# A change to a kernel

A Trainium2 kernel in Tile for eight cores. Each change is traced through the code before it is run; then its result is given, and at the end why.

## The inputs

From the reference program:

~~~python
kernel_name = 'mk_seq_preln_d1_jaxref_r4_62671c'
~~~

The reference program's inputs, by name, type and shape, before any split over the cores:

~~~text
L0_attn_x: bfloat16 [16, 512, 256]
L0_attn_A_log: bfloat16 [256, 16]
L0_attn_D_param: bfloat16 [256]
L0_attn_W_x: bfloat16 [96, 256]
L0_attn_W_dt: bfloat16 [256, 64]
L0_attn_b_dt: bfloat16 [256]
L0_ffn_sim_matrix: bfloat16 [256, 16]
L0_ffn_gates: bfloat16 [16]
L0_ffn_q_proj: bfloat16 [16, 256, 64]
L0_ffn_k_proj: bfloat16 [16, 256, 64]
L0_ffn_v_proj: bfloat16 [16, 256, 64]
L0_ffn_o_proj: bfloat16 [16, 64, 256]
~~~

## The kernel

This version passes the check below. Lines that stand in the diff are not repeated here, as marked.

~~~python
from concourse import mybir
import concourse.bass as bass
F = mybir.ActivationFunctionType
ALU = mybir.AluOpType
AX = mybir.AxisListType
BF = mybir.dt.bfloat16
F16 = mybir.dt.float16
F32 = mybir.dt.float32
U32 = mybir.dt.uint32
EPS = 1e-5
NS, L, D = 2, 512, 256
NT = NS * L // 128
NE, HD = 16, 64
NST = 16
def input_shard_spec():
    return {"L0_attn_x": (("core_a", "core_b", "hbm"), None, None)}
def kernel(tc, ins, outs):
    nc = tc.nc
    v, act, pe, gp = nc.vector, nc.scalar, nc.tensor, nc.gpsimd
    x_in = ins["L0_attn_x"]
    out = outs[0]
# ... lines 22 to 46 stand in the diff
        nc.scalar.dma_start(out=alog[:], in_=ins["L0_attn_A_log"].rearrange("(k p) n -> p k n", p=128))
        dpar = cst.tile([128, 2], BF, name="dpar")
        nc.scalar.dma_start(out=dpar[:], in_=ins["L0_attn_D_param"].rearrange("(k p) -> p k", p=128))
        sim = cst.tile([128, 2, NE], BF, name="sim")
        nc.scalar.dma_start(out=sim[:], in_=ins["L0_ffn_sim_matrix"].rearrange("(k p) e -> p k e", p=128))
# ... lines 52 to 69 stand in the diff
        iota = cst.tile([128, NE], F32, name="iota")
        gp.iota(iota[:], pattern=[[1, NE]], base=0, channel_multiplier=0, allow_small_or_imprecise_dtypes=True)
        nhalf = cst.tile([128, 16], F32, name="nhalf")
# ... lines 73 to 332 stand in the diff
~~~

## The check

Each version is built for the chip and then run in the instruction-level simulator with its race detector on. The run must end, and the outputs must be finite and agree with the reference within bounds. A version can fail by a data race, a semaphore race, a deadlock, NaN or inf, wrong values, a read of memory that it has not written, or a refusal by the build. The simulator fills memory that was never written with NaN and refuses most reads of bytes that still belong to an earlier tile. Tile gives a tile its slot at its first write; tiles of one tag take their slots in the order in which the code first writes them, while other ready work may be reordered; a deadlock over slots is found when the kernel is built.

## Change 1, to the kernel above

~~~diff
--- before.py
+++ after.py
@@ -22,25 +22,29 @@
     from contextlib import ExitStack
     with ExitStack() as ctx:
         cst = ctx.enter_context(tc.sbuf_pool(name="cst", bufs=1))
-        big = ctx.enter_context(tc.sbuf_pool(name="big", bufs=3))
+        shr = ctx.enter_context(tc.sbuf_pool(name="shr", bufs=1))
         big2 = ctx.enter_context(tc.sbuf_pool(name="big2", bufs=2))
         wk = ctx.enter_context(tc.sbuf_pool(name="wk", bufs=2))
         sm = ctx.enter_context(tc.sbuf_pool(name="sm", bufs=4))
         ps_b = ctx.enter_context(tc.psum_pool(name="ps_b", bufs=2))
-        ps_y = ctx.enter_context(tc.psum_pool(name="ps_y", bufs=1))
+        ps_y = ctx.enter_context(tc.psum_pool(name="ps_y", bufs=2))
         ps_p = ctx.enter_context(tc.psum_pool(name="ps_p", bufs=2))
-        ps_m = ctx.enter_context(tc.psum_pool(name="ps_m", bufs=3))
+        ps_m = ctx.enter_context(tc.psum_pool(name="ps_m", bufs=2))
         dram = ctx.enter_context(tc.tile_pool(name="dr", bufs=1, space=bass.MemoryType.DRAM))
         def bank(pool, name, dt=F32):
             n = 512 if dt == F32 else 1024
             return pool.tile([128, n], dt, name=name)
+        H16 = F16
         xs = cst.tile([128, NT, D], BF, name="xs")
-        for s in range(NS):
-            nc.sync.dma_start(out=xs[:, 4 * s:4 * s + 4, :], in_=x_in[s].rearrange("(j p) d -> p j d", p=128))
+        xv = x_in.rearrange("s (j p) d -> p j s d", p=128)
+        xsv = xs[:].rearrange("p (j s) d -> p j s d", s=2)
+        nc.sync.dma_start(out=xsv[:, 0], in_=xv[:, 0])
         wx_s = cst.tile([96, D], BF, name="wx_s")
         nc.scalar.dma_start(out=wx_s[:], in_=ins["L0_attn_W_x"][:, :])
         wdt_s = cst.tile([128, 2, 64], BF, name="wdt_s")
         nc.scalar.dma_start(out=wdt_s[:], in_=ins["L0_attn_W_dt"].rearrange("(k p) r -> p k r", p=128))
+        for j in range(1, 4):
+            nc.sync.dma_start(out=xsv[:, j], in_=xv[:, j])
         wdtT = cst.tile([65, D], BF, name="wdtT")
         nc.scalar.dma_start(out=wdtT[64:65, :], in_=ins["L0_attn_b_dt"][:].unsqueeze(0))
         alog = cst.tile([128, 2, NST], BF, name="alog")
@@ -52,18 +56,22 @@
         gat = cst.tile([128, NE], BF, name="gat")
         nc.scalar.dma_start(out=gat[:], in_=ins["L0_ffn_gates"][:].partition_broadcast(128))
         wall = cst.tile([128, 2, 3072], BF, name="wall")
-        for k in range(2):
-            dst = wall[:, k, 0:2048].rearrange("p (e s d) -> p e s d", e=NE, s=2)
-            nc.sync.dma_start(out=dst[:, :, 0, :], in_=ins["L0_ffn_q_proj"][:, k * 128:(k + 1) * 128, :].rearrange("e c d -> c e d"))
-            nc.sync.dma_start(out=dst[:, :, 1, :], in_=ins["L0_ffn_k_proj"][:, k * 128:(k + 1) * 128, :].rearrange("e c d -> c e d"))
-            dv = wall[:, k, 2048:3072].rearrange("p (e d) -> p e d", e=NE)
-            nc.sync.dma_start(out=dv, in_=ins["L0_ffn_v_proj"][:, k * 128:(k + 1) * 128, :].rearrange("e c d -> c e d"))
         wo = cst.tile([128, 8, D], BF, name="wo")
-        nc.sync.dma_start(out=wo[:], in_=ins["L0_ffn_o_proj"].rearrange("(g two) d c -> (two d) g c", two=2))
-        ones = cst.tile([128, 128], BF, name="ones")
+        def load_big():
+            for k in range(2):
+                dst = wall[:, k, 0:2048].rearrange("p (e s d) -> p e s d", e=NE, s=2)
+                cs = slice(k * 128, (k + 1) * 128)
+                nc.sync.dma_start(out=dst[:, :, 0, :], in_=ins["L0_ffn_q_proj"][:, cs, :].rearrange("e c d -> c e d"))
+                nc.sync.dma_start(out=dst[:, :, 1, :], in_=ins["L0_ffn_k_proj"][:, cs, :].rearrange("e c d -> c e d"))
+                dv = wall[:, k, 2048:3072].rearrange("p (e d) -> p e d", e=NE)
+                nc.sync.dma_start(out=dv, in_=ins["L0_ffn_v_proj"][:, cs, :].rearrange("e c d -> c e d"))
+            nc.sync.dma_start(out=wo[:], in_=ins["L0_ffn_o_proj"].rearrange("(g two) d c -> (two d) g c", two=2))
+        ones = cst.tile([128, 128], H16, name="ones")
         v.memset(ones[:], 1.0)
-        ident = cst.tile([128, 128], BF, name="ident")
+        identb = cst.tile([128, 128], BF, name="identb")
+        ident = cst.tile([128, 128], H16, name="ident")
         gp.affine_select(out=ident[:], in_=ones[:], pattern=[[-1, 128]], compare_op=ALU.is_equal, fill=0.0, base=0, channel_multiplier=1)
+        v.tensor_copy(identb[:], ident[:])
         cmask = cst.tile([128, 128], BF, name="cmask")
         gp.memset(cmask[:], 0.0)
         gp.affine_select(out=cmask[:], in_=cmask[:], pattern=[[-1, 128]], compare_op=ALU.is_ge, fill=-1e30, base=0, channel_multiplier=1)
@@ -73,260 +81,311 @@
         v.memset(nhalf[:], -0.5)
         phalf = cst.tile([128, 16], F32, name="phalf")
         v.memset(phalf[:], 0.5)
+        dlT = cst.tile([65, NS * L], H16, name="dlT")
+        gp.memset(dlT[64:65, :], 1.0)
         wxT = cst.tile([128, 2, 96], BF, name="wxT")
         pt = bank(ps_m, "misc", BF)
         for k in range(2):
-            pe.transpose(pt[:, k * 128:k * 128 + 96], wx_s[:, k * 128:(k + 1) * 128], ident[0:96, 0:96])
-        for k in range(2):
-            act.copy(wxT[:, k, :], pt[:, k * 128:k * 128 + 96])
+            pe.transpose(pt[:, k * 128:k * 128 + 96], wx_s[:, k * 128:(k + 1) * 128], identb[0:96, 0:96])
+        act.copy(wxT[:], pt[:, 0:256].rearrange("p (k c) -> p k c", k=2)[:, :, 0:96])
         pt = bank(ps_m, "misc", BF)
         for k in range(2):
-            pe.transpose(pt[0:64, k * 128:(k + 1) * 128], wdt_s[:, k, :], ident[:])
+            pe.transpose(pt[0:64, k * 128:(k + 1) * 128], wdt_s[:, k, :], identb[:])
         act.copy(wdtT[0:64, :], pt[0:64, 0:256])
-        diagD = cst.tile([128, 2, 128], BF, name="diagD")
-        for k in range(2):
-            v.tensor_scalar(diagD[:, k, :], ident[:], dpar[:, k:k + 1], None, ALU.mult)
         st = cst.tile([128, NT, 6], F32, name="st")
         mv = cst.tile([128, NT, 2], F32, name="mv")
         rs = cst.tile([128, NT], F32, name="rs")
-        xn = cst.tile([128, NT, D], BF, name="xn")
-        xnT = cst.tile([128, 2, NS * L], BF, name="xnT")
-        dlT = cst.tile([65, NS * L], BF, name="dlT")
-        v.memset(dlT[64:65, :], 1.0)
-        bcT = cst.tile([96, NS * L], BF, name="bcT")
+        xn = cst.tile([128, NT, D], H16, name="xn")
+        xnT = cst.tile([128, 2, NS * L], H16, name="xnT")
+        bcT = cst.tile([96, NS * L], H16, name="bcT")
         btd = cst.tile([128, NT, NST], F32, name="btd")
         dtT = cst.tile([128, 2, NS * L], F32, name="dtT")
-        u = cst.tile([128, NT, D], BF, name="u")
-        cbt = []
-        cdr = dram.tile([NST, NS * L], BF, name="cdr")
-        for s in range(NS):
-            sl = slice(4 * s, 4 * s + 4)
-            tl = slice(L * s, L * s + L)
-            for i in range(4 * s, 4 * s + 4):
+        u = cst.tile([128, NT, D], H16, name="u")
+        cdr = dram.tile([NST, NS * L], H16, name="cdr")
+        cbs = {}
+        def load_c(j):
+            cb = big2.tile([128, NST, 256], H16, name="cb")
+            d = nc.sync.dma_start(out=cb[:], in_=cdr[:, j * 256:j * 256 + 256].partition_broadcast(128))
+            cbs[j] = cb
+            return d
+        def prologue(i0, i1):
+            n = i1 - i0
+            for i in range(i0, i1):
                 v.bn_stats(st[:, i, :], xs[:, i, :])
                 v.bn_aggr(mv[:, i, :], st[:, i, :])
-            v.tensor_scalar(rs[:, sl], mv[:, sl, 1], EPS, None, ALU.add)
-            gp.tensor_tensor(rs[:, sl], rs[:, sl], nhalf[:, 0:4], ALU.pow)
-            for i in range(4 * s, 4 * s + 4):
+            v.tensor_scalar(rs[:, i0:i1], mv[:, i0:i1, 1], EPS, None, ALU.add)
+            gp.tensor_tensor(rs[:, i0:i1], rs[:, i0:i1], nhalf[:, 0:n], ALU.pow)
+            for i in range(i0, i1):
                 v.tensor_scalar(xn[:, i, :], xs[:, i, :], mv[:, i, 0:1], rs[:, i:i + 1], ALU.subtract, ALU.mult)
-                pt = bank(ps_m, "misc", BF)
+            for q in range(i0, i1, 2):
+                pt = bank(ps_m, "misc", H16)
+                for i in (q, q + 1):
+                    for k in range(2):
+                        pe.transpose(pt[:, k * 256 + (i - q) * 128:k * 256 + (i - q) * 128 + 128], xn[:, i, k * 128:(k + 1) * 128], ident[:])
+                act.copy(xnT[:, :, q * 128:(q + 2) * 128], pt[:, 0:512].rearrange("p (k t) -> p k t", k=2))
+            pp = bank(ps_p, "pp")
+            tl = slice(i0 * 128, i1 * 128)
+            nt = n * 128
+            for k in range(2):
+                pe.matmul(pp[0:96, 0:nt], wxT[:, k, :], xnT[:, k, tl], start=k == 0, stop=k == 1)
+            act.copy(dlT[0:64, tl], pp[0:64, 0:nt])
+            act.copy(bcT[64:96, tl], pp[64:96, 0:nt])
+            nc.sync.dma_start(out=cdr[:, tl], in_=bcT[80:96, tl])
+            pbt = bank(ps_m, "misc")
+            for i in range(i0, i1):
                 for k in range(2):
-                    pe.transpose(pt[:, k * 128:(k + 1) * 128], xn[:, i, k * 128:(k + 1) * 128], ident[:])
-                act.copy(xnT[:, :, i * 128:(i + 1) * 128], pt[:, 0:256].rearrange("p (k t) -> p k t", k=2))
-            pp = bank(ps_p, "pp")
-            for k in range(2):
-                pe.matmul(pp[0:96, :], wxT[:, k, :], xnT[:, k, tl], start=k == 0, stop=k == 1)
-            act.copy(dlT[0:64, tl], pp[0:64, :])
-            act.copy(bcT[64:96, tl], pp[64:96, :])
-            nc.sync.dma_start(out=cdr[:, tl], in_=bcT[80:96, tl])
-            for hh in range(2):
-                cbt.append((L * s + 256 * hh))
-            pbt = bank(ps_m, "misc")
-            for i in range(4 * s, 4 * s + 4):
+                    pe.matmul(pbt[:, (i - i0) * 16:(i - i0) * 16 + 16], xnT[:, k, i * 128:(i + 1) * 128], wxT[:, k, 64:80], start=k == 0, stop=k == 1)
+            act.copy(btd[:, i0:i1, :], pbt[:, 0:n * 16].rearrange("p (j n) -> p j n", n=16))
+            if n == 2:
+                pd = bank(ps_p, "pp")
                 for k in range(2):
-                    pe.matmul(pbt[:, (i % 4) * 16:(i % 4) * 16 + 16], xnT[:, k, i * 128:(i + 1) * 128], wxT[:, k, 64:80], start=k == 0, stop=k == 1)
-            act.copy(btd[:, sl, :], pbt[:, 0:64].rearrange("p (j n) -> p j n", j=4))
-            for k in range(2):
+                    pe.matmul(pd[:, k * 256:k * 256 + 256], wdtT[:, k * 128:(k + 1) * 128], dlT[:, tl], start=True, stop=True)
+                act.activation(dtT[:, :, tl], pd[:].rearrange("p (k t) -> p k t", k=2), F.Softplus)
+            else:
+                for k in range(2):
+                    pd = bank(ps_p, "pp")
+                    pe.matmul(pd[:, 0:nt], wdtT[:, k * 128:(k + 1) * 128], dlT[:, tl], start=True, stop=True)
+                    act.activation(dtT[:, k, tl], pd[:, 0:nt], F.Softplus)
+            for q in range(i0, i1, 2):
                 pd = bank(ps_p, "pp")
-                pe.matmul(pd[:], wdtT[:, k * 128:(k + 1) * 128], dlT[:, tl], start=True, stop=True)
-                act.activation(dtT[:, k, tl], pd[:], F.Softplus)
-            for i2 in range(2):
-                pd = bank(ps_p, "pp")
-                for q in range(2):
-                    i = 4 * s + 2 * i2 + q
-                    pe.matmul(pd[:, q * 256:(q + 1) * 256], dlT[:, i * 128:(i + 1) * 128], wdtT[:, :], start=True, stop=True)
-                dtt = wk.tile([128, 2, D], BF, name="dtt")
+                for i in (q, q + 1):
+                    pe.matmul(pd[:, (i - q) * 256:(i - q + 1) * 256], dlT[:, i * 128:(i + 1) * 128], wdtT[:, :], start=True, stop=True)
+                dtt = wk.tile([128, 2, D], F32, name="dtt", bufs=1)
                 act.activation(dtt[:], pd[:].rearrange("p (q d) -> p q d", q=2), F.Softplus)
-                i0 = 4 * s + 2 * i2
-                v.tensor_tensor(u[:, i0:i0 + 2, :], dtt[:], xn[:, i0:i0 + 2, :], ALU.mult)
+                v.tensor_tensor(u[:, q:q + 2, :], dtt[:], xn[:, q:q + 2, :], ALU.mult)
+        a_t = {}
+        def exps(i0, i1, k, n0, n1):
+            for n in range(n0, n1):
+                dst, off = a_t[i0]
+                if i0 == 0:
+                    act.activation(dst[:, k, :, n, 1:128], dtT[:, k, 0:256].rearrange("p (i t) -> p i t", i=2)[:, :, 1:128], F.Exp, scale=aneg[:, k, n:n + 1])
+                else:
+                    act.activation(dst[:, k, :, n, :], dtT[:, k, i0 * 128:i1 * 128].rearrange("p (i t) -> p i t", i=i1 - i0), F.Exp, scale=aneg[:, k, n:n + 1])
+        prologue(0, 2)
         aneg = cst.tile([128, 2, NST], F32, name="aneg")
         act.activation(aneg[:], alog[:], F.Exp)
         v.tensor_scalar(aneg[:], aneg[:], -1.0, None, ALU.mult)
-        sg = cst.tile([128, NE], F32, name="sg")
-        act.activation(sg[:], gat[:], F.Tanh, scale=0.5)
-        v.tensor_scalar(sg[:], sg[:], 0.5, 0.5, ALU.mult, ALU.add)
-        sq32 = cst.tile([128, 2, NE], F32, name="sq32")
-        v.tensor_tensor(sq32[:], sim[:], sim[:], ALU.mult)
-        ones32 = cst.tile([128, 128], F32, name="ones32")
-        v.memset(ones32[:], 1.0)
-        pn = bank(ps_m, "misc")
+        a0 = shr.tile([128, 2, 2, NST, 128], H16, name="a0", tag="shr")
+        a1 = cst.tile([128, 2, 6, NST, 128], H16, name="a1")
+        for i in range(2):
+            a_t[i] = (a0, i)
+        for i in range(2, NT):
+            a_t[i] = (a1, i - 2)
         for k in range(2):
-            pe.matmul(pn[:, 0:NE], ones32[:], sq32[:, k, :], start=k == 0, stop=k == 1)
-        rinve = cst.tile([128, NE], F32, name="rinve")
-        v.tensor_copy(rinve[:], pn[:, 0:NE])
-        gp.tensor_tensor(rinve[:], rinve[:], phalf[:], ALU.pow)
-        v.tensor_scalar(rinve[:], rinve[:], 1e-12, None, ALU.max)
-        v.reciprocal(rinve[:], rinve[:])
-        a_t = {}
-        def exps(s, j0, nj):
-            ag = big.tile([128, 2, 2, NST, 128], F16, name="ag")
-            for q in range(nj):
-                a_t[(s, j0 + q)] = ag[:, :, q]
-            t0 = L * s + j0 * 128
-            if j0 == 0:
-                gp.memset(ag[:, :, 0, :, 0:1], 0.0)
-            for k in range(2):
-                for n in range(NST):
-                    o = 0
-                    if j0 == 0:
-                        act.activation(ag[:, k, 0, n, 1:128], dtT[:, k, t0 + 1:t0 + 128], F.Exp, scale=aneg[:, k, n:n + 1])
-                        o = 1
-                    if nj > o:
-                        act.activation(ag[:, k, o:nj, n, :], dtT[:, k, t0 + o * 128:t0 + nj * 128].rearrange("p (j t) -> p j t", j=nj - o), F.Exp, scale=aneg[:, k, n:n + 1])
+            gp.memset(a0[:, k, :, :, 0:1], 0.0)
+        d = load_c(0)
+        with tc.issue_after(d.ins):
+            load_big()
+        exps(0, 2, 0, 0, 16)
+        diagD = cst.tile([128, 2, 128], H16, name="diagD")
         ost = cst.tile([128, NT, D], BF, name="ost")
         qT = cst.tile([64, NS * L], BF, name="qT")
         kT = cst.tile([64, NS * L], BF, name="kT")
         vv = cst.tile([128, NT, HD], BF, name="vv")
-        fixs = {}
-        for s in range(NS):
-            for j in range(4):
-                i = 4 * s + j
-                if i == 0:
-                    exps(0, 0, 1)
-                    exps(0, 1, 1)
-                if i % 2 == 0 and i + 2 < NT:
-                    exps((i + 2) // 4, (i + 2) % 4, 2)
-                if i % 2 == 0:
-                    cb = big2.tile([128, NST, 256], BF, name="cb")
-                    nc.sync.dma_start(out=cb[:], in_=cdr[:, i * 128:i * 128 + 256].partition_broadcast(128))
-                dgb = wk.tile([128, NST, 128], BF, name="dgb")
-                gp.affine_select(out=dgb[:], in_=btd[:, i, :].unsqueeze(2).to_broadcast([128, NST, 128]), pattern=[[0, NST], [-1, 128]], compare_op=ALU.is_equal, fill=0.0, base=0, channel_multiplier=1)
-                yp = bank(ps_y, "yp")
-                pe.matmul(yp[:, 0:D], ident[:], xs[:, i, :], start=True, stop=False)
+        kTv = kT[:].rearrange("p (j s t) -> p j s t", s=2, t=128)
+        fixs, dgbs, yps = {}, {}, {}
+        simN = cst.tile([128, 2, NE], H16, name="simN")
+        sg = cst.tile([128, NE], F32, name="sg")
+        def ffn_consts():
+            for k in range(2):
+                v.tensor_scalar(diagD[:, k, :], ident[:], dpar[:, k:k + 1], None, ALU.mult)
+            act.activation(sg[:], gat[:], F.Tanh, scale=0.5)
+            v.tensor_scalar(sg[:], sg[:], 0.5, 0.5, ALU.mult, ALU.add)
+            sq32 = cst.tile([128, 2, NE], F32, name="sq32")
+            v.tensor_tensor(sq32[:], sim[:], sim[:], ALU.mult)
+            ones32 = cst.tile([128, 128], F32, name="ones32")
+            gp.memset(ones32[:], 1.0)
+            pn = bank(ps_m, "misc")
+            for k in range(2):
+                pe.matmul(pn[:, 0:NE], ones32[:], sq32[:, k, :], start=k == 0, stop=k == 1)
+            rinve = cst.tile([128, NE], F32, name="rinve")
+            v.tensor_copy(rinve[:], pn[:, 0:NE])
+            gp.tensor_tensor(rinve[:], rinve[:], phalf[:], ALU.pow)
+            v.tensor_scalar(rinve[:], rinve[:], 1e-12, None, ALU.max)
+            v.reciprocal(rinve[:], rinve[:])
+            for k in range(2):
+                v.tensor_tensor(simN[:, k, :], sim[:, k, :], rinve[:], ALU.mult)
+        def diag(dst, col):
+            gp.affine_select(out=dst, in_=col.unsqueeze(2).to_broadcast([128, NST, 128]), pattern=[[0, NST], [-1, 128]], compare_op=ALU.is_equal, fill=0.0, base=0, channel_multiplier=1)
+        def scan_k(tiles, k):
+            for i in tiles:
+                if k == 0:
+                    dgb = wk.tile([128, NST, 128], H16, name="dgb")
+                    diag(dgb[:], btd[:, i, :])
+                    dgbs[i] = dgb
+                if i >= 2:
+                    ad, off = a_t[i]
+                    gp.memset(ad[:, k, off, :, 0:1], 0.0)
+            hs = {i: wk.tile([128, NST, 128], H16, name="h", bufs=5) for i in tiles}
+            for g in range(4):
+                for i in tiles:
+                    ad, off = a_t[i]
+                    av = ad[:, k, off]
+                    fix = fixs.get((i, k))
+                    h = hs[i]
+                    pb = bank(ps_b, "pb")
+                    pe.matmul(pb[:], u[:, i, k * 128:(k + 1) * 128], dgbs[i][:, 4 * g:4 * g + 4, :], start=True, stop=fix is None)
+                    if fix is not None:
+                        pe.matmul(pb[:].rearrange("p (n t) -> p n t", n=4)[:, :, 0], ident[:], fix[:, 4 * g:4 * g + 4], start=False, stop=True)
+                    v.tensor_tensor_scan(h[:, 4 * g:4 * g + 4, :].rearrange("p n t -> p (n t)"), av[:, 4 * g:4 * g + 4, :].rearrange("p n t -> p (n t)"), pb[:], 0.0, ALU.mult, ALU.add)
+            for i in tiles:
+                h = hs[i]
+                if i + 2 < NT:
+                    fix = sm.tile([128, NST], H16, name="fix", bufs=6)
+                    ad, off = a_t[i + 2]
+                    v.tensor_tensor(fix[:].unsqueeze(2), ad[:, k, off, :, 0:1], h[:, :, 127:128], ALU.mult)
+                    fixs[(i + 2, k)] = fix
+                if k == 0:
+                    yp = bank(ps_y, "yp")
+                    yps[i] = yp
+                    pe.matmul(yp[:, 0:D], identb[:], xs[:, i, :], start=True, stop=False)
+                    for kk in range(2):
+                        pe.matmul(yp[:, kk * 128:(kk + 1) * 128], xnT[:, kk, i * 128:(i + 1) * 128], diagD[:, kk, :], start=False, stop=False)
+                yp = yps[i]
+                hc = h
+                ct = cbs[i // 2][:, :, (i % 2) * 128:(i % 2) * 128 + 128]
+                for (e, n0, n1) in ((gp, 0, 8), (gp, 8, 16)):
+                    e.tensor_tensor(hc[:, n0:n1, :], h[:, n0:n1, :], ct[:, n0:n1, :], ALU.mult)
+                for n in range(NST):
+                    pe.matmul(yp[:, k * 128:(k + 1) * 128], hc[:, n, :], ident[:], start=False, stop=(k == 1 and n == NST - 1))
+        F_ = {}
+        def ffn_a(i):
+            yp = yps[i]
+            st2 = sm.tile([128, 6], F32, name="st2")
+            mv2 = sm.tile([128, 2], F32, name="mv2")
+            v.bn_stats(st2[:], yp[:, 0:D])
+            v.bn_aggr(mv2[:], st2[:])
+            r2 = sm.tile([128, 1], F32, name="r2")
+            v.tensor_scalar(r2[:], mv2[:, 1:2], EPS, None, ALU.add)
+            gp.tensor_tensor(r2[:], r2[:], nhalf[:, 0:1], ALU.pow)
+            x1 = wk.tile([128, D], BF, name="x1")
+            act.copy(x1[:], yp[:, 0:D])
+            xn2 = wk.tile([128, D], H16, name="xn2")
+            v.tensor_scalar(xn2[:], yp[:, 0:D], mv2[:, 0:1], r2[:], ALU.subtract, ALU.mult)
+            rn = sm.tile([128, 1], F32, name="rn")
+            v.scalar_tensor_tensor(rn[:], mv2[:, 1:2], r2[:], r2[:], ALU.mult, ALU.mult)
+            v.tensor_scalar(rn[:], rn[:], float(D), 1e-24, ALU.mult, ALU.max)
+            gp.tensor_tensor(rn[:], rn[:], nhalf[:, 0:1], ALU.pow)
+            pt = bank(ps_m, "misc", H16)
+            for k in range(2):
+                pe.transpose(pt[:, k * 128:(k + 1) * 128], xn2[:, k * 128:(k + 1) * 128], ident[:])
+            x2T = wk.tile([128, 2, 128], H16, name="x2T")
+            act.copy(x2T[:], pt[:, 0:256].rearrange("p (k t) -> p k t", k=2))
+            pl = bank(ps_m, "misc")
+            for k in range(2):
+                pe.matmul(pl[:, 0:NE], x2T[:, k, :], simN[:, k, :], start=k == 0, stop=k == 1)
+            lg = sm.tile([128, NE], F32, name="lg")
+            v.scalar_tensor_tensor(lg[:], pl[:, 0:NE], rn[:], sg[:], ALU.mult, ALU.subtract)
+            qa = wk.tile([128, 3072], BF, name="qa")
+            for c in range(6):
+                pp = bank(ps_p, "pp")
                 for k in range(2):
-                    pe.matmul(yp[:, k * 128:(k + 1) * 128], xnT[:, k, i * 128:(i + 1) * 128], diagD[:, k, :], start=False, stop=False)
-                for k in range(2):
-                    fix = fixs.get((i, k))
-                    av = a_t[(s, j)][:, k]
-                    if fix is not None:
-                        gp.memset(av[:, :, 0:1], 0.0)
-                    h = wk.tile([128, NST, 128], BF, name="h", bufs=3)
-                    for g in range(4):
-                        pb = bank(ps_b, "pb")
-                        pe.matmul(pb[:], u[:, i, k * 128:(k + 1) * 128], dgb[:, 4 * g:4 * g + 4, :], start=True, stop=j == 0)
-                        if j > 0:
-                            pe.matmul(pb[:].rearrange("p (n t) -> p n t", n=4)[:, :, 0], ident[:], fix[:, 4 * g:4 * g + 4], start=False, stop=True)
-                        v.tensor_tensor_scan(h[:, 4 * g:4 * g + 4, :].rearrange("p n t -> p (n t)"), av[:, 4 * g:4 * g + 4, :].rearrange("p n t -> p (n t)"), pb[:], 0.0, ALU.mult, ALU.add)
-                    if j < 3:
-                        fix = sm.tile([128, NST], BF, name="fix")
-                        v.tensor_tensor(fix[:].unsqueeze(2), a_t[(s, j + 1)][:, k, :, 0:1], h[:, :, 127:128], ALU.mult)
-                        fixs[(i + 1, k)] = fix
-                    hc = wk.tile([128, NST, 128], BF, name="hc", bufs=3)
-                    ct = cb[:, :, (i % 2) * 128:(i % 2) * 128 + 128]
-                    for (e, n0, n1) in ((gp, 0, 4), (gp, 4, 8), (gp, 8, 12), (v, 12, 16)):
-                        e.tensor_tensor(hc[:, n0:n1, :], h[:, n0:n1, :], ct[:, n0:n1, :], ALU.mult)
-                    for n in range(NST):
-                        pe.matmul(yp[:, k * 128:(k + 1) * 128], hc[:, n, :], ident[:], start=False, stop=(k == 1 and n == NST - 1))
-                st2 = sm.tile([128, 6], F32, name="st2")
-                mv2 = sm.tile([128, 2], F32, name="mv2")
-                v.bn_stats(st2[:], yp[:, 0:D])
-                v.bn_aggr(mv2[:], st2[:])
-                r2 = sm.tile([128, 1], F32, name="r2")
-                v.tensor_scalar(r2[:], mv2[:, 1:2], EPS, None, ALU.add)
-                gp.tensor_tensor(r2[:], r2[:], nhalf[:, 0:1], ALU.pow)
-                x1 = wk.tile([128, D], BF, name="x1")
-                act.copy(x1[:], yp[:, 0:D])
-                xn2 = wk.tile([128, D], BF, name="xn2")
-                v.tensor_scalar(xn2[:], yp[:, 0:D], mv2[:, 0:1], r2[:], ALU.subtract, ALU.mult)
-                rn = sm.tile([128, 1], F32, name="rn")
-                v.scalar_tensor_tensor(rn[:], mv2[:, 1:2], r2[:], r2[:], ALU.mult, ALU.mult)
-                v.tensor_scalar(rn[:], rn[:], float(D), None, ALU.mult)
-                gp.tensor_tensor(rn[:], rn[:], phalf[:, 0:1], ALU.pow)
-                v.tensor_scalar(rn[:], rn[:], 1e-12, None, ALU.max)
-                v.reciprocal(rn[:], rn[:])
-                pt = bank(ps_m, "misc", BF)
-                for k in range(2):
-                    pe.transpose(pt[:, k * 128:(k + 1) * 128], xn2[:, k * 128:(k + 1) * 128], ident[:])
-                x2T = wk.tile([128, 2, 128], BF, name="x2T")
-                act.copy(x2T[:], pt[:, 0:256].rearrange("p (k t) -> p k t", k=2))
-                pl = bank(ps_m, "misc")
-                for k in range(2):
-                    pe.matmul(pl[:, 0:NE], x2T[:, k, :], sim[:, k, :], start=k == 0, stop=k == 1)
-                lg = sm.tile([128, NE], F32, name="lg")
-                v.scalar_tensor_tensor(lg[:], pl[:, 0:NE], rn[:], rinve[:], ALU.mult, ALU.mult)
-                v.tensor_tensor(lg[:], lg[:], sg[:], ALU.subtract)
-                m8 = sm.tile([128, 8], F32, name="m8")
-                i8 = sm.tile([128, 8], U32, name="i8")
-                v.max(m8[:], lg[:])
-                v.max_index(i8[:], m8[:], lg[:])
-                idf = sm.tile([128, 2], F32, name="idf")
-                v.tensor_copy(idf[:], i8[:, 0:2])
-                fb = sm.tile([128, NE], F32, name="fb")
-                v.tensor_scalar(fb[:], iota[:], idf[:, 1:2], None, ALU.is_equal)
-                v.scalar_tensor_tensor(fb[:], iota[:], idf[:, 0:1], fb[:], ALU.is_equal, ALU.add)
-                ina = sm.tile([128, 1], F32, name="ina")
-                v.tensor_scalar(ina[:], m8[:, 0:1], 0.0, None, ALU.is_le)
-                acm = sm.tile([128, NE], F32, name="acm")
-                v.tensor_scalar(acm[:], lg[:], 0.0, None, ALU.is_gt)
-                msk = sm.tile([128, NE], F32, name="msk")
-                v.scalar_tensor_tensor(msk[:], fb[:], ina[:], acm[:], ALU.mult, ALU.max)
-                v.tensor_scalar(lg[:], lg[:], 0.0, None, ALU.max)
-                nm = sm.tile([128, 1], F32, name="nm")
-                v.tensor_scalar(nm[:], m8[:, 0:1], -1.0, 0.0, ALU.mult, ALU.min)
-                ew = sm.tile([128, NE], F32, name="ew")
-                act.activation(ew[:], lg[:], F.Exp, bias=nm[:])
-                ws = sm.tile([128, 1], F32, name="ws")
-                rw = sm.tile([128, NE], F32, name="rw")
-                v.scalar_tensor_tensor(rw[:], ew[:], 1.0, msk[:], ALU.mult, ALU.mult, accum_out=ws[:])
-                v.reciprocal(ws[:], ws[:])
-                v.tensor_scalar(rw[:], rw[:], ws[:], None, ALU.mult)
-                dgw = wk.tile([128, NE, 128], BF, name="dgw")
-                gp.affine_select(out=dgw[:], in_=rw[:].unsqueeze(2).to_broadcast([128, NE, 128]), pattern=[[0, NE], [-1, 128]], compare_op=ALU.is_equal, fill=0.0, base=0, channel_multiplier=1)
-                qa = wk.tile([128, 3072], BF, name="qa")
-                for c in range(6):
-                    pp = bank(ps_p, "pp")
-                    for k in range(2):
-                        pe.matmul(pp[:], x2T[:, k, :], wall[:, k, c * 512:(c + 1) * 512], start=k == 0, stop=k == 1)
-                    act.copy(qa[:, c * 512:(c + 1) * 512], pp[:])
-                pq = bank(ps_m, "misc")
-                for e in range(NE):
-                    pe.matmul(pq[:, 0:128], qa[:, e * 128:(e + 1) * 128], dgw[:, e, :], start=e == 0, stop=e == NE - 1)
-                ti = slice(i * 128, (i + 1) * 128)
-                act.mul(qT[:, ti], pq[0:64, 0:128], 0.125)
-                v.tensor_copy(kT[:, ti], pq[64:128, 0:128])
-                pv = bank(ps_m, "misc")
-                for e in range(NE):
-                    pe.matmul(pv[:, 0:HD], dgw[:, e, :], qa[:, 2048 + e * HD:2048 + (e + 1) * HD], start=e == 0, stop=e == NE - 1)
-                act.copy(vv[:, i, :], pv[:, 0:HD])
-                nk = (j + 1) * 128
-                sc = bank(ps_m, "misc")
-                pe.matmul(sc[:, 0:nk], qT[:, ti], kT[:, L * s:L * s + nk], start=True, stop=False)
-                pe.matmul(sc[:, nk - 128:nk], ident[:], cmask[:], start=False, stop=True)
-                mx = sm.tile([128, 1], F32, name="mx")
-                v.tensor_reduce(mx[:], sc[:, 0:nk], AX.X, ALU.max, negate=True)
-                pr = wk.tile([128, L], BF, name="pr")
-                rsum = sm.tile([128, 1], F32, name="rsum")
-                act.activation(pr[:, 0:nk], sc[:, 0:nk], F.Exp, bias=mx[:], accum_out=rsum[:])
-                v.reciprocal(rsum[:], rsum[:])
-                pt = bank(ps_m, "misc", BF)
-                for b in range(j + 1):
-                    pe.transpose(pt[:, b * 128:(b + 1) * 128], pr[:, b * 128:(b + 1) * 128], ident[:])
-                prT = wk.tile([128, L], BF, name="prT")
-                v.tensor_copy(prT[:, 0:nk], pt[:, 0:nk])
-                pa = bank(ps_m, "misc")
-                for b in range(j + 1):
-                    pe.matmul(pa[:, 0:HD], prT[:, b * 128:(b + 1) * 128], vv[:, 4 * s + b, :], start=b == 0, stop=b == j)
-                at = wk.tile([128, HD], BF, name="at")
-                act.mul(at[:], pa[:, 0:HD], rsum[:])
-                mx_t = wk.tile([128, 8, 128], BF, name="mx_t")
-                dgv = dgw[:].rearrange("p (g two) t -> p g two t", two=2)
-                for hf in range(2):
-                    pm = bank(ps_m, "misc")
-                    for two in range(2):
-                        pe.matmul(pm[two * 64:two * 64 + 64, :], at[:], dgv[:, 4 * hf:4 * hf + 4, two, :], start=True, stop=True)
-                    act.copy(mx_t[:, 4 * hf:4 * hf + 4, :], pm[:].rearrange("p (g t) -> p g t", g=4))
-                po = bank(ps_p, "pp")
-                pe.matmul(po[:, 0:D], ident[:], x1[:], start=True, stop=False)
-                for g in range(8):
-                    pe.matmul(po[:, 0:D], mx_t[:, g, :], wo[:, g, :], start=False, stop=g == 7)
-                act.copy(ost[:, i, :], po[:, 0:D])
-                if j % 2 == 0:
-                    continue
-                ev = big2.tile([128, 8, 2, D], BF, name="ev")
-                with tc.collective(replica_groups=[list(range(8))], shared_outs=[ev[:]], sems=1) as cc:
-                    (recv,) = cc.sems
-                    cc.remote_dma_broadcast_einops(ev[:].rearrange("p r j d -> p r (j d)"), ost[:, i - 1:i + 1, :].rearrange("p j d -> p (j d)"), remote_sem=recv, repeat="R p f -> S p R f")
-                    cc.wait_inc(recv, 16, acquire=[ev[:]])
-                ov = out.rearrange("(r s) (j p) d -> s p r j d", s=NS, p=128)
-                for r in range(8):
-                    (nc.sync if r % 2 else nc.scalar).dma_start(out=ov[s][:, r, j - 1:j + 1], in_=ev[:, r])
+                    pe.matmul(pp[:], x2T[:, k, :], wall[:, k, c * 512:(c + 1) * 512], start=k == 0, stop=k == 1)
+                act.copy(qa[:, c * 512:(c + 1) * 512], pp[:])
+            m8 = sm.tile([128, 8], F32, name="m8")
+            i8 = sm.tile([128, 8], U32, name="i8")
+            v.max(m8[:], lg[:])
+            v.max_index(i8[:], m8[:], lg[:])
+            ina = sm.tile([128, 1], U32, name="ina")
+            v.tensor_scalar(ina[:], m8[:, 0:1], 0.0, None, ALU.is_le)
+            nm = sm.tile([128, 1], F32, name="nm")
+            v.tensor_scalar(nm[:], m8[:, 0:1], -1.0, 0.0, ALU.mult, ALU.min)
+            gl = sm.tile([128, NE], F32, name="gl")
+            v.tensor_scalar(gl[:], lg[:], 0.0, None, ALU.max)
+            ew = sm.tile([128, NE], F32, name="ew")
+            act.activation(ew[:], gl[:], F.Exp, bias=nm[:])
+            msk = sm.tile([128, NE], F32, name="msk")
+            v.tensor_scalar(msk[:], iota[:], i8[:, 1:2], ina[:], ALU.is_equal, ALU.mult)
+            v.scalar_tensor_tensor(msk[:], iota[:], i8[:, 0:1], msk[:], ALU.is_equal, ALU.max)
+            v.scalar_tensor_tensor(msk[:], lg[:], 0.0, msk[:], ALU.is_gt, ALU.max)
+            ws = sm.tile([128, 1], F32, name="ws")
+            rw = sm.tile([128, NE], F32, name="rw")
+            v.scalar_tensor_tensor(rw[:], ew[:], 1.0, msk[:], ALU.mult, ALU.mult, accum_out=ws[:])
+            v.reciprocal(ws[:], ws[:])
+            v.tensor_scalar(rw[:], rw[:], ws[:], None, ALU.mult)
+            dgw = wk.tile([128, NE, 128], BF, name="dgw")
+            diag(dgw[:], rw[:])
+            F_[i] = (x1, qa, dgw)
+        def ffn_b(i):
+            j, s = i // 2, i % 2
+            x1, qa, dgw = F_[i]
+            pq = bank(ps_m, "misc")
+            for e in range(NE):
+                pe.matmul(pq[:, 0:128], qa[:, e * 128:(e + 1) * 128], dgw[:, e, :], start=e == 0, stop=e == NE - 1)
+            ti = slice(i * 128, (i + 1) * 128)
+            act.mul(qT[:, ti], pq[0:64, 0:128], 0.125)
+            act.copy(kT[:, ti], pq[64:128, 0:128])
+            pv = bank(ps_m, "misc")
+            for e in range(NE):
+                pe.matmul(pv[:, 0:HD], dgw[:, e, :], qa[:, 2048 + e * HD:2048 + (e + 1) * HD], start=e == 0, stop=e == NE - 1)
+            act.copy(vv[:, i, :], pv[:, 0:HD])
+            nk = (j + 1) * 128
+            sc = bank(ps_m, "misc")
+            pe.matmul(sc[:, 0:nk], qT[:, ti], kTv[:, 0:j + 1, s, :], start=True, stop=False)
+            pe.matmul(sc[:, nk - 128:nk], identb[:], cmask[:], start=False, stop=True)
+            mx = sm.tile([128, 1], F32, name="mx")
+            v.tensor_reduce(mx[:], sc[:, 0:nk], AX.X, ALU.max, negate=True)
+            pr = wk.tile([128, L], BF, name="pr")
+            rsum = sm.tile([128, 1], F32, name="rsum")
+            act.activation(pr[:, 0:nk], sc[:, 0:nk], F.Exp, bias=mx[:], accum_out=rsum[:])
+            v.reciprocal(rsum[:], rsum[:])
+            pt = bank(ps_m, "misc", BF)
+            for b in range(j + 1):
+                pe.transpose(pt[:, b * 128:(b + 1) * 128], pr[:, b * 128:(b + 1) * 128], identb[:])
+            prT = wk.tile([128, L], BF, name="prT")
+            v.tensor_copy(prT[:, 0:nk], pt[:, 0:nk])
+            pa = bank(ps_m, "misc")
+            for b in range(j + 1):
+                pe.matmul(pa[:, 0:HD], prT[:, b * 128:(b + 1) * 128], vv[:, 2 * b + s, :], start=b == 0, stop=b == j)
+            at = wk.tile([128, HD], BF, name="at")
+            act.mul(at[:], pa[:, 0:HD], rsum[:])
+            mx_t = wk.tile([128, 8, 128], BF, name="mx_t")
+            dgv = dgw[:].rearrange("p (g two) t -> p g two t", two=2)
+            for hf in range(2):
+                pm = bank(ps_m, "misc")
+                for two in range(2):
+                    pe.matmul(pm[two * 64:two * 64 + 64, :], at[:], dgv[:, 4 * hf:4 * hf + 4, two, :], start=True, stop=True)
+                act.copy(mx_t[:, 4 * hf:4 * hf + 4, :], pm[:].rearrange("p (g t) -> p g t", g=4))
+            po = bank(ps_p, "pp")
+            pe.matmul(po[:, 0:D], identb[:], x1[:], start=True, stop=False)
+            for g in range(8):
+                pe.matmul(po[:, 0:D], mx_t[:, g, :], wo[:, g, :], start=False, stop=g == 7)
+            act.copy(ost[:, i, :], po[:, 0:D])
+        ov = out.rearrange("(r s) (j p) d -> p j r s d", s=NS, p=128)
+        def gather(i0, i1):
+            n = i1 - i0
+            ev = shr.tile([128, 8, n, D], BF, name="ev", tag="shr")
+            with tc.collective(replica_groups=[list(range(8))], shared_outs=[ev[:]], sems=1) as cc:
+                (recv,) = cc.sems
+                cc.remote_dma_broadcast_einops(ev[:].rearrange("p r j d -> p r (j d)"), ost[:, i0:i1, :].rearrange("p j d -> p (j d)"), remote_sem=recv, repeat="R p f -> S p R f")
+                cc.wait_inc(recv, 16, acquire=[ev[:]])
+            for q in range(n):
+                i = i0 + q
+                nc.sync.dma_start(out=ov[:, i // 2, :, i % 2, :], in_=ev[:, :, q, :])
+        scan_k([0, 1], 0)
+        prologue(2, 6)
+        prologue(6, 8)
+        exps(0, 2, 1, 0, 16)
+        ffn_consts()
+        scan_k([0, 1], 1)
+        load_c(1)
+        exps(2, 8, 0, 0, 16)
+        scan_k([2], 0)
+        ffn_a(0)
+        exps(2, 8, 1, 0, 16)
+        scan_k([2], 1)
+        ffn_b(0)
+        load_c(2)
+        scan_k([3], 0); ffn_a(1); scan_k([3], 1); ffn_b(1)
+        gather(0, 2)
+        scan_k([4], 0); ffn_a(2); scan_k([4], 1); ffn_b(2)
+        load_c(3)
+        scan_k([5], 0); ffn_a(3); scan_k([5], 1); ffn_b(3)
+        gather(2, 4)
+        ffn_a(4); scan_k([6], 0); ffn_b(4); scan_k([6], 1); ffn_a(5)
+        scan_k([7], 0); ffn_b(5); ffn_a(6)
+        gather(4, 6)
+        scan_k([7], 1); ffn_b(6)
+        gather(6, 7)
+        ffn_a(7); ffn_b(7)
+        gather(7, 8)
~~~

### Trace

1. Hunks in the diff's order.
 - Pools: `big` goes; `shr` (one slot, tag `shr`) arrives. PSUM becomes ps_b 2, ps_y 2, ps_p 2, ps_m 2.
 - Input loads: `xs` now holds tile `2*j + s` and arrives in four DMAs. `wall` and `wo` loads move into `load_big`.
 - Constants: `ones`, `ident` become F16, `identb` is the BF copy; `dlT` moves up.
 - Prologue: a function over tiles `i0..i1`, called for (0,2), (2,6), (6,8). `xn`, `xnT`, `bcT`, `u`, `cdr` become F16; `dtt` is F32 with one slot.
 - Decay: `a0` in `shr` for tiles 0 and 1, `a1` in `cst` for tiles 2 to 7, filled by `exps`.
 - Constants for the FFN, and with them `diagD`, are written in `ffn_consts`.
 - Scan: `scan_k(tiles, k)`, in-place `hc = h`, fix carried from tile i to i+2. FFN is split into `ffn_a` and `ffn_b`; `gather` uses `shr`.
 - The closing list of calls sets the emission order.

2. PSUM count: 2+2+2+2 = 8 tiles of one 2 KiB bank, which is all 8 banks. `bank(ps_m, "misc", H16)` takes 1024 two-byte elements, still 2048 bytes. It fits exactly.

3. SBUF, bytes per partition. `cst`: `a1` 2·6·16·128·2 = 49152, `wall` 12288, `dtT` 8192, six at 4096 (`xs`, `wo`, `xn`, `xnT`, `u`, `ost`) = 24576, four at 2048 (`dlT`, `bcT`, `qT`, `kT`) = 8192, the rest about 6.3 KB; near 108.7 KB. `shr` 16384, `cb` 2·8192 = 16384. `wk`: dtt 2048, dgb 8192, h 20480, x1/xn2/x2T 3072, qa 12288, dgw 8192, pr and prT 4096, at 256, mx_t 4096 = 62720. `sm` below 3 KB. The sum is about 207.1 KB against about 208 KiB. About 5.8 KB remain, so space does not decide.

4. Does the tile order match? `xs[:].rearrange("p (j s) d -> p j s d", s=2)` makes index i = 2j+s. `ffn_b` uses `j, s = i // 2, i % 2`, keys `kTv[:, 0:j + 1, s, :]`, values `vv[:, 2 * b + s, :]`, and `gather` uses the output `ov[:, i // 2, :, i % 2, :]`. For i=5: j=2, s=1, keys 1, 3, 5. These agree, and carrying the scan from i to i+2 keeps one sequence.

5. `prologue(0, 2)`: n=2, nt=256. `pd` is 512 fp32 wide, holding both k. `nhalf[:, 0:2]` is written by the memset. For (2,6), nt=512 fills one bank; both `dtT` halves are written. `cdr[:, tl]` for (0,2) precedes `load_c(0)`, which reads columns 0 to 255. `load_c(1)` reads 256 to 511, written by `prologue(2, 6)` before it. Closed by that order.

6. The `yp` slots: `scan_k([0, 1], 0)` takes both. `scan_k([2], 0)` first writes the third `yp` before `ffn_a(0)`, which frees the first. Could this lock? The readers of `yp0` are `bn_stats`, `act.copy` and the `xn2` `tensor_scalar`, with a Pool `pow` between. None needs a PE result issued after the blocked matmul; the scans of tile 2 need only `pb` matmuls issued before it. So the slot frees without a cycle. Tiles 3, 4 and 5 repeat the pattern; `ffn_a(4)` precedes `scan_k([6], 0)`, and `ffn_a(5)` precedes `scan_k([7], 0)`.

7. `h` is overwritten in place by the Pool. The fix reads `h[:, :, 127:128]` before the multiply in code order, so the tracked write-after-read keeps it. At most four fixes are live ((2,0), (3,0), (2,1), (3,1)) against 6 slots.

8. Who writes the fix's other operand? At the first call, `scan_k([0, 1], 0)`, tiles i=0 and 1 satisfy `if i + 2 < NT:` and run
 `v.tensor_tensor(fix[:].unsqueeze(2), ad[:, k, off, :, 0:1], h[:, :, 127:128], ALU.mult)` with `a_t[2] = (a1, 0)` and `a_t[3] = (a1, 1)`. It reads column 0 of `a1[:, 0, 0]` and `a1[:, 0, 1]`.
 Earlier writes of `a1`: `gp.memset(a0[:, k, :, :, 0:1], 0.0)` and `exps(0, 2, 0, 0, 16)` touch `a0` only. The memset inside `scan_k` needs `i >= 2`. The first writer is `exps(2, 8, 0, 0, 16)`, emitted after `scan_k([0, 1], 1)`. Even its source, `dtT` from column 256, comes from `prologue(2, 6)`, after this scan call. So at code order the read precedes every write, for k=0.
 For k=1, `scan_k([0, 1], 1)` likewise reads `a1[:, 1, ...]` before `exps(2, 8, 1, 0, 16)`.

9. Could the scheduler move the `exps` ahead and cure it? Dependences follow the traced order: a later write over an earlier read is a write-after-read, so the `exps` must stay behind. The read therefore meets unwritten bytes on every schedule.

10. Second look at the same call: when k==0 it runs
 `pe.matmul(yp[:, kk * 128:(kk + 1) * 128], xnT[...], diagD[:, kk, :], start=False, stop=False)`.
 `diagD` is only allocated before; its one writer, `v.tensor_scalar(diagD[:, k, :], ident[:], dpar[:, k:k + 1], ...)`, moved from the setup into `ffn_consts()`, called after `scan_k([0, 1], 0)`. The removed block wrote it long before the loop. So this too is a read of memory never written, feeding `yp0` and `yp1`.

11. Other names: `aneg` is written before `exps` is first called; `simN` and `sg` by `ffn_consts` before `ffn_a(0)`; `wall` and `wo` by `load_big` before any FFN. `ina` and `i8` are both U32, matching the Trainium skill's rule, on scalar operands, that two pointer scalars share a dtype. For matmuls mixing BF and F16 (`wxT` with `xnT`) the Trainium skill does not say.

12. `gather(0, 2)` takes `shr` after the last use of `a0` in `scan_k([0, 1], 1)`; `ev` is 8192 bytes in a 16384-byte slot, and later gathers wait for the slot.

13. Weighing: steps 8 and 10 both give a read before any write, certain on every schedule. In code order the `a1` read for tile 0's fix comes first, the `diagD` read next. NaN would follow, yet the unwritten read is the earlier event. A build complaint about a tile read before its first write would be the same fault. The forecast is a read of never-written memory.

Verdict before the run: it reads memory that it has not written, or goes out of bounds (chance of passing: 3 in 100).

### Result

The version read memory that it had not written, or went out of bounds.

~~~text
concourse.bass_interp.WorkerFailure: Worker process crashed during simulation: 1 (exit code 1), 2 (exit code 1), 3 (exit code 1), 4 (exit code 1), 5 (exit code 1), 6 (exit code 1), 7 (exit code 1), 8 (exit code 1)
Worker 1 raised RuntimeError: Attempt to read data for sbuf tensor diagD_250 (id: 39) accessed memory that's uninitialized
(The other workers' errors are in this exception's `raised`, and on stderr.)
~~~

## Trying a fix

Step 10 found this fault: diagD_250 is the `diagD` that `scan_k([0, 1], 0)` reads before `ffn_consts()` writes it. Its writes must return before the scans. Step 8's equally early `a1` read is mended by saving h's tail and multiplying it when the receiving tile starts.

~~~diff
--- before.py
+++ after.py
@@ -179,4 +179,6 @@
         exps(0, 2, 0, 0, 16)
         diagD = cst.tile([128, 2, 128], H16, name="diagD")
+        for k in range(2):
+            v.tensor_scalar(diagD[:, k, :], ident[:], dpar[:, k:k + 1], None, ALU.mult)
         ost = cst.tile([128, NT, D], BF, name="ost")
         qT = cst.tile([64, NS * L], BF, name="qT")
@@ -188,6 +190,4 @@
         sg = cst.tile([128, NE], F32, name="sg")
         def ffn_consts():
-            for k in range(2):
-                v.tensor_scalar(diagD[:, k, :], ident[:], dpar[:, k:k + 1], None, ALU.mult)
             act.activation(sg[:], gat[:], F.Tanh, scale=0.5)
             v.tensor_scalar(sg[:], sg[:], 0.5, 0.5, ALU.mult, ALU.add)
@@ -216,4 +216,6 @@
                 if i >= 2:
                     ad, off = a_t[i]
+                    fix = fixs[(i, k)]
+                    v.tensor_tensor(fix[:].unsqueeze(2), ad[:, k, off, :, 0:1], fix[:].unsqueeze(2), ALU.mult)
                     gp.memset(ad[:, k, off, :, 0:1], 0.0)
             hs = {i: wk.tile([128, NST, 128], H16, name="h", bufs=5) for i in tiles}
@@ -233,6 +235,5 @@
                 if i + 2 < NT:
                     fix = sm.tile([128, NST], H16, name="fix", bufs=6)
-                    ad, off = a_t[i + 2]
-                    v.tensor_tensor(fix[:].unsqueeze(2), ad[:, k, off, :, 0:1], h[:, :, 127:128], ALU.mult)
+                    v.tensor_copy(fix[:].unsqueeze(2), h[:, :, 127:128])
                     fixs[(i + 2, k)] = fix
                 if k == 0:
~~~

`diagD` is written before every scan, and each `a1` column 0 is read for its fix only after `exps(2, 8, k, 0, 16)` and before its memset. The tail is copied before the Pool overwrites `h`; F16 to F16 loses nothing. No tile is added, and at most four fixes are live against six slots. The remaining risk is what the early stop hid: F16 accuracy, U32 pointer scalars, and the collectives that share slot `shr`. None shows a fault, so passing is likelier. Chance of passing: 77 in 100.

The patched version passed the check.

The run confirms that `diagD` and each `a1` column are now written before they are read, though the two mends were tested only together; nothing ran on a chip. The patch cures the fault and keeps the first scan ahead of `prologue(2, 6)`. It gives up having the fix product ready early: only h's tail is saved, and the multiply joins the receiving tile's call. It adds a vector instruction per carried fix. The `diagD` writes return to a place before the scans.

## Why change 1 failed

The rule comes from the check: here the simulator refuses a read of bytes never written, by a matmul or a vector instruction, and an allocation writes nothing. Before the change, `diagD` was written in setup, ahead of the tile loop, and `exps` filled the next tile's decay before a fix read its column 0.

A chip would be harmed too: by the code the matmul would add products with leftover bytes into the `yp` of tiles 0 and 1. Not run on a chip.

The trace in hindsight. Steps 8 and 10 decided it, and both hold. Step 13 ranks by code order, "the `a1` read for tile 0's fix comes first, the `diagD` read next"; that is the printed order, but the run stopped at `diagD`. The `a1` read waits for `h`, while the `diagD` matmul reads no `h`, which likely explains it. The result settles that the build lets such a read through, the doubt left in step 13. The `a1` fault has no message of its own, and step 9's "on every schedule" was not run. The patched version has neither early read: the fix keeps only the tail until its own tile starts, after the `exps` that fills that column.

To carry over. When writes move into a helper function or the call order is rearranged, check for each tile the helper writes that no earlier call, such as a first scan, reads bytes of it that nothing has written yet.
